# A change to a kernel

A Trainium2 kernel in Tile. Each change is traced through the code before it is run; then its result is given, and at the end why.

## The inputs

The reference program's inputs, by name, type and shape:

~~~text
x: float32 [2, 1024, 256]
ctx_1024: float32 [2, 77, 256]
L0_attn_Wq: float32 [256, 1024]
L0_attn_Wk: float32 [256, 1024]
L0_attn_Wv: float32 [256, 1024]
L0_attn_Wo: float32 [1024, 256]
L0_attn_W_feat: float32 [64, 128]
L0_xattn_Wq: float32 [256, 256]
L0_xattn_Wk: float32 [256, 256]
L0_xattn_Wv: float32 [256, 256]
L0_xattn_lambda_q1: float32 [8]
L0_xattn_lambda_q2: float32 [8]
L0_xattn_lambda_k1: float32 [8]
L0_xattn_lambda_k2: float32 [8]
L0_ffn_gate_w: float32 [16, 256]
L0_ffn_e_bias: float32 [16]
L0_ffn_gate_proj: float32 [16, 128, 256]
L0_ffn_up_proj: float32 [16, 128, 256]
L0_ffn_down_proj: float32 [16, 256, 128]
L0_ffn_shared_gate_w: float32 [128, 256]
L0_ffn_shared_up_w: float32 [128, 256]
L0_ffn_shared_down_w: float32 [256, 128]
~~~

## The kernel

This version passes the check below. Parts that the changes do not touch are left out, as marked.

~~~python
import math
from contextlib import ExitStack
import concourse.bass as bass
import concourse.tile as tile
from concourse import mybir
from concourse.bass import ts
from concourse.masks import make_identity
from concourse._compat import with_exitstack
FP = mybir.dt.float32
FR = mybir.dt.float32r
BF = mybir.dt.bfloat16
HP = mybir.dt.float16
I32 = mybir.dt.int32
U32 = mybir.dt.uint32
AF = mybir.ActivationFunctionType
ALU = mybir.AluOpType
AX = mybir.AxisListType
P = 128
B, T, D = 2, 1024, 256
BLK = 512
NBLK = B * T // BLK
BPB = T // BLK
NT = BLK // P
KC = D // P
H, HD, NF = 16, 64, 128
NPAIR = H // 2
QP = 2
EPS_DEN = 1e-6
NCTX = 77
XH, XHALF, XDH = 16, 8, 16
LAMBDA_INIT = 0.8
NSTK, SR, SH = 8, 32, 4
VCH = -(-XH // 2 * NCTX // P)
VLAST = XH // 2 * NCTX - (VCH - 1) * P
XU = 2
VHD = 3
NE, INTER = 16, 128
TOP_K = 4
GROUPS = ((0, 3), (3, 4))
TMAX = max((b - a) * NT for a, b in GROUPS)
NG, EPG = 4, 4
TOPK_GROUP, SCALING = 2, 2.5
LN_EPS = 1e-5
NTAB = SH + VCH * VHD + P + 2 * TMAX
FMAX = 3.4028234663852886e38
def bc(ap, shape):
    return ap.to_broadcast(shape)
def halves(h):
    return slice(h * HD, (h + 1) * HD), slice((1 - h) * HD, (2 - h) * HD)
@with_exitstack
def decoder_layer(
    ctx: ExitStack,
    tc: tile.TileContext,
    x, xT, ctxT,
    a_wq, a_wk, a_wv, a_wo, a_wf,
    x_wqT, x_wkT, x_wvT, lq1, lq2, lk1, lk2,
# ... lines 57 to 59 left out
):
    nc = tc.nc
    PSUM = bass.MemoryType.PSUM
    const = ctx.enter_context(tc.tile_pool(name="const", bufs=1))
    psum = ctx.enter_context(tc.tile_pool(name="psum", bufs=2, space=PSUM))
    BANKS = {"pj": 2, "nm": 2, "x": 4}
    PS = {
        "pj": "pv ppq ppk pfqp pfkpT pat pk pxg py",
        "nm": "pn pS pyT po pgu",
        "x": "s pkx pvx pt pq pd pxo pl pgs pso pc ptok",
    }
    PS = {n: tag for tag, names in PS.items() for n in names.split()}
    def ps(shape, name):
        tag = PS[name]
        return psum.tile(shape, FP, tag=tag, name=name, bufs=BANKS[tag])
    xs = [const.tile([P, NT, D], FP, name=f"xs{i}") for i in range(NBLK)]
    ident = const.tile([P, P], FP, name="ident")
    make_identity(nc, ident)
    causal = const.tile([P, P], FP, name="causal")
    nc.gpsimd.memset(causal, 1.0)
    nc.gpsimd.affine_select(
        out=causal, in_=causal, pattern=[[1, P]], compare_op=ALU.is_ge,
        fill=0.0, base=0, channel_multiplier=-1,
    )
    lnf = const.tile([P, 1], FP, name="lnf")
    nc.gpsimd.memset(lnf, -0.5 * math.log(NF))
    mhalf = const.tile([P, NT], FP, name="mhalf")
    nc.gpsimd.memset(mhalf, -0.5)
    before = const.tile([P, NE, NE], FP, name="before")
# ... lines 89 to 93 left out
    tab = const.tile([P, NTAB], FP, name="tab")
    nc.sync.dma_start(out=tab, in_=tables)
    own = tab[:, 0:SH]
    vown = tab[:, SH : SH + VCH * VHD].rearrange("p (c h) -> p c h", h=VHD)
    at = SH + VCH * VHD
    col, thr = tab[:, at : at + P], tab[:, at + P : at + P + TMAX]
    tokf = tab[:, at + P + TMAX :]
    tok = const.tile([P, TMAX], HP, name="tok")
    nc.vector.tensor_copy(tok, tokf)
    ones = const.tile([P, P], BF, name="ones")
    nc.gpsimd.memset(ones, 1.0)
    tri = const.tile([P, P], BF, name="tri")
# ... lines 106 to 110 left out
    bias = const.tile([P, NE], FP, name="bias")
    lam4 = const.tile([P, 4, XHALF], FP, name="lam4")
# ... lines 113 to 115 left out
    def split(hi, lo, src):
        nc.vector.tensor_copy(hi, src)
        nc.gpsimd.tensor_tensor(lo, src, hi.bitcast(FP), ALU.subtract)
    def mm3(out, terms):
        passes = []
        for (lh, ll), (rh, rl) in terms:
            passes += [(lh, rh), (lh, rl), (ll, rh)]
        for n, (l, r) in enumerate(passes):
            nc.tensor.matmul(
                out, l, r, start=(n == 0), stop=(n == len(passes) - 1)
            )
    def layernorm(xb, n, who):
        mv = stats.tile([P, n, 2], FP, tag=f"mv{who}", name="mv")
        for t in range(n):
            st = stats.tile([P, 6], FP, tag=f"st{who}", name="st")
            nc.vector.bn_stats(st, xb[:, t, :])
            nc.vector.bn_aggr(mv[:, t, :], st)
        ve = stats.tile([P, n], FP, tag=f"ve{who}", name="ve")
        nc.vector.tensor_scalar(ve, mv[:, :, 1], LN_EPS, None, ALU.add)
        rstd = stats.tile([P, n], FP, tag=f"rstd{who}", name="rstd")
        nc.gpsimd.tensor_tensor(rstd, ve, mhalf[:, 0:n], ALU.pow)
        shift = stats.tile([P, n], FP, tag=f"shift{who}", name="shift")
        nc.vector.scalar_tensor_tensor(
            shift, mv[:, :, 0], -1.0, rstd, ALU.mult, ALU.mult
        )
        for t in range(n):
            nc.scalar.activation(
                xb[:, t, :], xb[:, t, :], AF.Identity,
                scale=rstd[:, t : t + 1], bias=shift[:, t : t + 1],
            )
    stats = ctx.enter_context(tc.tile_pool(name="st", bufs=2))
    w2 = ctx.enter_context(tc.tile_pool(name="w2", bufs=1))
    pb = ctx.enter_context(tc.tile_pool(name="pb", bufs=2))
    dram = ctx.enter_context(
        tc.tile_pool(name="dram", bufs=1, space=bass.MemoryType.DRAM)
    )
    p1 = ExitStack()
    w1 = p1.enter_context(tc.tile_pool(name="w1", bufs=1))
    pa = p1.enter_context(tc.tile_pool(name="pa", bufs=2))
    ph = p1.enter_context(tc.tile_pool(name="ph", bufs=3))
    wf_raw = w1.tile([P, NF], FP, name="wf_raw")
    nc.sync.dma_start(out=wf_raw[0:HD, :], in_=a_wf)
    nc.sync.dma_start(out=wf_raw[HD:P, :], in_=a_wf)
    wf = []
    for h in range(2):
        mine, other = halves(h)
        w = w1.tile([P, NF], FP, name=f"wf{h}")
        nc.vector.tensor_copy(w[mine, :], wf_raw[mine, :])
        nc.gpsimd.memset(w[other, :], -0.5)
        wf.append(w)
    def load_xT(i):
        h = pa.tile([P, KC, BLK], FR, tag="xTh", name=f"xTh{i}", bufs=1)
        l = pa.tile([P, KC, BLK], FR, tag="xTl", name=f"xTl{i}", bufs=1)
        for kc in range(KC):
            raw = pa.tile([P, BLK], FP, tag="raw", name=f"xraw{i}", bufs=2)
            nc.sync.dma_start(out=raw, in_=xT[ts(kc, P), ts(i, BLK)])
            split(h[:, kc, :], l[:, kc, :], raw)
        return h, l
    def load_x(i):
        nc.sync.dma_start(
            out=xs[i], in_=x[ts(i, BLK), :].rearrange("(t p) d -> p t d", p=P)
        )
    def load_w(src, rows, cols, shape, tag, name, bufs):
        raw = pa.tile(shape, FP, tag="raw", name=f"{name}r", bufs=2)
        nc.sync.dma_start(
            out=raw, in_=src[rows, cols].rearrange("(c p) n -> p c n", p=P)
        )
        h = pa.tile(shape, FR, tag=f"{tag}h", name=f"{name}h", bufs=bufs)
        l = pa.tile(shape, FR, tag=f"{tag}l", name=f"{name}l", bufs=bufs)
        split(h, l, raw)
        return h, l
    def values(xTb, wvh):
        vx = pa.tile([P, NT, 2 * QP, HD + 1], FP, tag="vx", name="vx")
        nc.gpsimd.memset(vx[:, :, :, HD : HD + 1], 1.0)
        for c2 in range(NT // 2):
            pv = ps([P, 2, 2 * QP * HD], "pv")
            for cc in range(2):
                c = 2 * c2 + cc
                mm3(pv[:, cc, :], [
                    ((xTb[0][:, kc, ts(c, P)], xTb[1][:, kc, ts(c, P)]),
                     (wvh[0][:, kc, :], wvh[1][:, kc, :])) for kc in range(KC)
                ])
            nc.scalar.copy(
                vx[:, ts(c2, 2), :, 0:HD], pv.rearrange("p c (h d) -> p c h d", d=HD)
            )
        return vx
    def stacks(xTb, w, nm):
        pp = ps([P, BLK], f"pp{nm}")
        mm3(pp, [((w[0][:, kc, :], w[1][:, kc, :]),
                  (xTb[0][:, kc, :], xTb[1][:, kc, :])) for kc in range(KC)])
        out = []
        for h in range(2):
            mine, other = halves(h)
            s = pa.tile([P, BLK], FP, tag="st", name=f"{nm}s{h}", bufs=6)
            nc.scalar.copy(s[mine, :], pp[mine, :])
            nc.scalar.activation(s[other, :], pp[mine, :], AF.Square)
            out.append(s)
        return out
    def feature(s, h, nm):
        pf = ps([P, BLK], f"pf{nm}")
        nc.tensor.matmul(pf, wf[h], s, start=True, stop=True)
        f = ph.tile([P, BLK], FP, tag=nm, name=nm, bufs=4 if nm == "qp" else 2)
        nc.scalar.activation(f, pf, AF.Exp, bias=lnf)
        return f
    def inside(qp, kpT, last):
        pat = ps([P, NT, P], "pat")
        for c in range(NT):
            nc.tensor.matmul(
                pat[:, c, :], kpT[:, ts(c, P)], qp[:, ts(c, P)], start=True, stop=True
            )
        at = ph.tile([P, NT, P], FP, tag="at", name="at", bufs=2)
        nc.vector.scalar_tensor_tensor(
            at, pat, FMAX, bc(causal.unsqueeze(1), [P, NT, P]), ALU.min, ALU.mult
        )
        n = NT - 1 if last else NT
        pk = ps([P, NT, NF], "pk")
        for c in range(n):
            nc.tensor.transpose(pk[:, c, :], kpT[:, ts(c, P)], ident)
        kp = ph.tile([P, NT, NF], FP, tag="kp", name="kp", bufs=2)
        nc.scalar.copy(kp[:, 0:n, :], pk[:, 0:n, :])
        return at, kp
    state = [None] * NPAIR
    def outputs(pr, first, last, qps, ats, kps, vx, yTh, yTl):
        hp = pr % QP
        y = pa.tile([P, NT, 2 * HD], FP, tag="y", name="y", bufs=1)
        for c2 in range(NT // 2):
            pn = ps([P, 2, 2, HD + 1], "pn")
            for cc in range(2):
                c = 2 * c2 + cc
                S = None if first and c == 0 else state[pr]
                if not (last and c == NT - 1):
                    pS = ps([P, 2, HD + 1], "pS")
                    for h in range(2):
                        nc.tensor.matmul(
                            pS[:, h, :], kps[h][:, c, :], vx[:, c, 2 * hp + h, :],
                            start=True, stop=True,
                        )
                    kept = {"tag": f"S{pr}", "bufs": 1} if c == NT - 1 else {"tag": "S"}
                    Sn = pa.tile([P, 2, HD + 1], FP, name=f"S{pr}", **kept)
                    if S is None:
                        nc.vector.tensor_copy(Sn, pS)
                    else:
                        nc.vector.tensor_tensor(Sn, pS, S, ALU.add)
                    state[pr] = Sn
                for h in range(2):
                    nc.tensor.matmul(
                        pn[:, cc, h, :], ats[h][:, c, :], vx[:, c, 2 * hp + h, :],
                        start=True, stop=(S is None),
                    )
                    if S is not None:
                        nc.tensor.matmul(
                            pn[:, cc, h, :], qps[h][:, ts(c, P)], S[:, h, :],
                            start=False, stop=True,
                        )
            den = stats.tile([P, 2, 2], FP, tag="den", name="den")
            nc.vector.tensor_scalar(den, pn[:, :, :, HD], EPS_DEN, None, ALU.add)
            rec = stats.tile([P, 2, 2], FP, tag="rec", name="rec")
            nc.vector.reciprocal(rec, den)
            nc.vector.tensor_tensor(
                y[:, ts(c2, 2), :].rearrange("p c (h d) -> p c h d", h=2),
                pn[:, :, :, 0:HD],
                bc(rec.unsqueeze(3), [P, 2, 2, HD]),
                ALU.mult,
            )
        return y
    def turned(pr, y, yTh, yTl):
        hp = pr % QP
        pyT = ps([P, NT, P], "pyT")
        for c in range(NT):
            nc.tensor.transpose(pyT[:, c, :], y[:, c, :], ident)
        pyT = pyT.rearrange("p c t -> p (c t)")
        nc.scalar.copy(yTh[:, hp, :], pyT)
        nc.vector.tensor_tensor(
            yTl[:, hp, :], pyT, yTh[:, hp, :].bitcast(FP), ALU.subtract
        )
    def projected(i, qt, yTh, yTl):
        woh = load_w(a_wo, ts(qt, QP * P), ALL, [P, QP, D], "wo", f"wo{qt}", 1)
        for t2 in range(NT // 2):
            po = ps([P, 2, D], "po")
            for tt in range(2):
                t = 2 * t2 + tt
                mm3(po[:, tt, :], [
                    ((yTh[:, hp, ts(t, P)], yTl[:, hp, ts(t, P)]),
                     (woh[0][:, hp, :], woh[1][:, hp, :]))
                    for hp in range(QP)
                ])
            nc.vector.tensor_tensor(
                xs[i][:, ts(t2, 2), :], po, xs[i][:, ts(t2, 2), :], ALU.add
            )
        if qt == NPAIR // QP - 1:
            layernorm(xs[i], NT, "a")
    ALL = slice(0, D)
    def attention():
        made = {}
        def first_part(i, pr):
            if pr == 0:
                made["x"] = load_xT(i)
                load_x(i)
            wqk = [
                load_w(w, ALL, ts(pr, P), [P, KC, P], f"w{nm}", f"w{nm}{pr}", 2)
                for w, nm in ((a_wq, "q"), (a_wk, "k"))
            ]
            made["stacks"] = [
                stacks(made["x"], w, nm) for w, nm in zip(wqk, ("q", "k"))
            ]
            if pr % QP == 0:
                qt = pr // QP
                wvh = load_w(
                    a_wv, ALL, ts(qt, QP * P), [P, KC, QP * P], "wv", f"wv{qt}", 1
                )
                made["vx"] = values(made["x"], wvh)
        order = [(i, pr) for i in range(NBLK) for pr in range(NPAIR)]
        first_part(*order[0])
        behind = None
        for n, (i, pr) in enumerate(order):
            first = i % BPB == 0
            last = i % BPB == BPB - 1
            (qst, kst), vx = made["stacks"], made["vx"]
            feats = [
                (feature(qst[h], h, "qp"), feature(kst[h], h, "kpT")) for h in range(2)
            ]
            if behind is not None:
                turned(*behind[1])
                if behind[0] is not None:
                    projected(*behind[0])
            ats, kps = zip(*[inside(*feats[h], last) for h in range(2)])
            if n + 1 < len(order):
                first_part(*order[n + 1])
            if pr % QP == 0:
                yTh = pa.tile([P, QP, BLK], FR, tag="yTh", name="yTh", bufs=1)
                yTl = pa.tile([P, QP, BLK], FR, tag="yTl", name="yTl", bufs=1)
            y = outputs(
                pr, first, last, [f[0] for f in feats], ats, kps, vx, yTh, yTl
            )
            done = (i, pr // QP, yTh, yTl) if pr % QP == QP - 1 else None
            behind = (done, (pr, y, yTh, yTl))
            yield i
        turned(*behind[1])
        projected(*behind[0])
    def load2(src, n, name):
        t = w2.tile([P, KC, n], FP, name=name)
        nc.sync.dma_start(out=t, in_=src.rearrange("(kc p) n -> p kc n", p=P))
        return t
    def cross_weights():
        xwq = w2.tile([P, KC, D], FP, name="xwq")
        nc.sync.dma_start(out=xwq, in_=x_wqT.rearrange("(kc p) n -> p kc n", p=P))
        lprod = w2.tile([P, 2, XHALF], FP, name="lprod")
        nc.vector.tensor_tensor(lprod, lam4[:, 0:2, :], lam4[:, 2:4, :], ALU.mult)
        lsum = w2.tile([P, 2], FP, name="lsum")
        nc.vector.tensor_reduce(lsum, lprod, AX.X, ALU.add)
        lexp = w2.tile([P, 2], FP, name="lexp")
        nc.scalar.activation(lexp, lsum, AF.Exp)
        nlam = w2.tile([P, 1], FP, name="nlam")
        nc.vector.tensor_scalar(
            nlam, lexp[:, 1:2], lexp[:, 0:1], LAMBDA_INIT, ALU.subtract, ALU.subtract
        )
        return xwq, nlam
    def context(b):
        cT = pb.tile([P, KC, NCTX], FP, tag="cT", name="cT", bufs=1)
        nc.sync.dma_start(out=cT, in_=ctxT[b].rearrange("(kc p) n -> p kc n", p=P))
        xwk = pb.tile([P, KC, D], FP, tag="e", name="xwk")
        nc.sync.dma_start(out=xwk, in_=x_wkT.rearrange("(kc p) n -> p kc n", p=P))
        kq = pb.tile([P, 2, 2, NCTX], FP, tag="t2", name="kq")
# ... lines 379 to 387 left out
        kdr = dram.tile([2, 2, P, NCTX], FP, name=f"kdr{b}")
# ... lines 389 to 392 left out
        kst = pb.tile([P, NSTK, NCTX], FP, tag="e", name="kst")
# ... lines 394 to 398 left out
        kd = w2.tile([P, NSTK, SH, NCTX], FR, tag="kd", name=f"kd{b}")
# ... lines 400 to 404 left out
        xwv = pb.tile([P, KC, D], FP, tag="e", name="xwv")
        nc.sync.dma_start(out=xwv, in_=x_wvT.rearrange("(kc p) n -> p kc n", p=P))
        pv = ps([NCTX, D], "pvx")
        for kc in range(KC):
# ... lines 409 to 411 left out
        vc = pb.tile([NCTX, D], FP, tag="t2", name="vc")
        nc.scalar.copy(vc, pv)
        vdr = dram.tile([2, XH // 2 * NCTX, XDH], FP, name=f"vdr{b}")
# ... lines 415 to 419 left out
        vf = pb.tile([P, 2, VCH, XDH], FP, tag="vf", name="vf", bufs=1)
# ... lines 421 to 429 left out
        vbd = w2.tile([P, 2, VCH, VHD, XDH], FP, tag="vbd", name=f"vbd{b}")
# ... lines 431 to 440 left out
    def transposed(xb, nm):
        xT_ = pb.tile([P, KC, XU * P], FP, tag="xa", name=nm)
        pt = ps([P, KC, XU, P], "pt")
        for kc in range(KC):
            for t in range(XU):
                nc.tensor.transpose(pt[:, kc, t, :], xb[:, t, ts(kc, P)], ident)
        nc.scalar.copy(xT_, pt.rearrange("p k t n -> p k (t n)"))
        return xT_
    def mm(out, terms):
        for n, (l, r) in enumerate(terms):
            nc.tensor.matmul(out, l, r, start=(n == 0), stop=(n == len(terms) - 1))
    SCALE = 1.0 / math.sqrt(XHALF)
    def cross_queries(i, u, xwq):
        x1 = transposed(xs[i][:, ts(u, XU), :], "x1")
        n = XU * P
        qx = pb.tile([P, 2, 2, n], FP, tag="e", name="qx")
# ... lines 457 to 461 left out
        qdr = dram.tile([2, 2, P, n], FP, name=f"qdr{i}{u}")
# ... lines 463 to 466 left out
        qst = pb.tile([P, NSTK, n], FR, tag="qst", name="qst", bufs=2)
# ... lines 468 to 473 left out
    def cross_weigh(qst, g, kd, nlam):
        e = pb.tile([P, XH, NCTX], FP, tag="e", name="e")
        mx = stats.tile([P, XH], FP, tag="mx", name="mx")
        for m in range(NSTK // 2):
            s = ps([P, SH, NCTX], "s")
            nc.tensor.matmul(
                s, qst[:, g * NSTK // 2 + m, :], kd[:, g * NSTK // 2 + m],
                start=True, stop=True,
            )
            hs = ts(m, SH)
            nc.vector.tensor_reduce(mx[:, hs], s, AX.X, ALU.max)
            nc.vector.tensor_tensor(
                e[:, hs, :], s, bc(mx[:, hs].unsqueeze(2), [P, SH, NCTX]), ALU.subtract
            )
        nc.scalar.activation(e, e, AF.Exp, scale=SCALE)
        den = stats.tile([P, XH], FP, tag="xden", name="xden")
        nc.vector.tensor_reduce(den, e, AX.X, ALU.add)
        r = stats.tile([P, XH], FP, tag="xr", name="xr", bufs=3)
        nc.vector.reciprocal(r, den)
        r2 = r.rearrange("p (h s) -> p h s", s=2)
        c = stats.tile([P, XH // 2], FP, tag="xc", name="xc")
        nc.vector.scalar_tensor_tensor(
            c, r2[:, :, 1], nlam, den.rearrange("p (h s) -> p h s", s=2)[:, :, 0],
            ALU.mult, ALU.mult,
        )
        e2 = e.rearrange("p (h s) n -> p h s n", s=2)
        d = pb.tile([P, XH // 2, NCTX], FP, tag="d", name="d")
        n = XH // 4
        for h in range(n):
            nc.vector.scalar_tensor_tensor(
                d[:, h, :], e2[:, h, 1, :], c[:, h : h + 1], e2[:, h, 0, :],
                ALU.mult, ALU.add,
            )
        nc.gpsimd.tensor_tensor(
            d[:, n:], e2[:, n:, 1, :], bc(c[:, n:].unsqueeze(2), [P, XH // 2 - n, NCTX]),
            ALU.mult,
        )
        nc.gpsimd.tensor_tensor(d[:, n:], d[:, n:], e2[:, n:, 0, :], ALU.add)
        return d.rearrange("p h n -> p (h n)"), r2[:, :, 0]
    def cross_out(i, t, g, d, r, vbd):
        parts = []
        for c0, c1 in ((0, 4), (4, VCH)):
            pd = ps([P, 4, P], "pd")
            dT = pb.tile([P, 4, P], FP, tag="t2", name="dT")
            rows = P if c1 < VCH else VLAST
            for c in range(c0, c1):
                nc.tensor.transpose(
                    pd[0:rows, c - c0, :], d[:, c * P : c * P + rows], ident
                )
            nc.scalar.copy(dT[0:rows, 0 : c1 - c0, :], pd[0:rows, 0 : c1 - c0, :])
            parts += [(c, rows, dT[0:rows, c - c0, :]) for c in range(c0, c1)]
        po = ps([P, XH // 2 * XDH], "pxo")
        for c, rows, dTc in parts:
            h0 = c * P // NCTX
            nh = (c * P + rows - 1) // NCTX - h0 + 1
            nc.tensor.matmul(
                po[:, h0 * XDH : (h0 + nh) * XDH], dTc,
                vbd[0:rows, g, c, 0:nh, :].rearrange("p h d -> p (h d)"),
                start=(c == 0), stop=(c == VCH - 1), skip_group_check=True,
            )
        o = stats.tile([P, XH // 2, XDH], FP, tag="xo", name="xo")
        nc.vector.tensor_tensor(
            o, po.rearrange("p (h d) -> p h d", d=XDH),
            bc(r.unsqueeze(2), [P, XH // 2, XDH]), ALU.mult,
        )
        xb = xs[i][:, t, ts(g, XH // 2 * XDH)]
        nc.vector.tensor_tensor(xb, o.rearrange("p h d -> p (h d)"), xb, ALU.add)
    def moe_weights(pool):
        gw = pool.tile([P, KC, NE], FP, name="gw")
        nc.sync.dma_start(out=gw, in_=gate_wT.rearrange("(kc p) n -> p kc n", p=P))
        sh = pool.tile([P, 3, D], FP, name="sh")
        for kc in range(KC):
            nc.sync.dma_start(out=sh[:, kc, 0:INTER], in_=sgT[ts(kc, P), :])
            nc.sync.dma_start(out=sh[:, kc, INTER:D], in_=suT[ts(kc, P), :])
        nc.sync.dma_start(out=sh[:, KC, :], in_=sdT)
        return gw, sh
    def rank(val, n, tag):
        other = bc(val.unsqueeze(2), [P, XU, n, n])
        mine = bc(val.unsqueeze(3), [P, XU, n, n])
        eq = pb.tile([P, XU, n, n], FP, tag="t2", name="eq")
        gt = pb.tile([P, XU, n, n], FP, tag="t2", name="gt")
        nc.vector.tensor_tensor(eq, other, mine, ALU.is_equal)
        nc.vector.tensor_tensor(
            eq, eq, bc(before[:, 0:n, 0:n].unsqueeze(1), [P, XU, n, n]), ALU.mult
        )
        nc.vector.tensor_tensor(gt, other, mine, ALU.is_gt)
        nc.vector.tensor_tensor(gt, gt, eq, ALU.add)
        rk = stats.tile([P, XU, n], FP, tag=tag, name=tag)
        nc.vector.tensor_reduce(rk, gt, AX.X, ALU.add)
        return rk
    def route(i, u, gw, shared, batch):
        xb = xs[i][:, ts(u, XU), :]
        at = (i - batch["block"]) * NT + u * XU
        made = {}
        def logits():
            layernorm(xb, XU, "x")
            nc.sync.dma_start(
                out=batch["x2"][ts(at // XU, XU * P), :].rearrange("(t p) d -> p t d", p=P),
                in_=xb,
            )
            x2 = transposed(xb, "x2")
            pl = ps([P, XU, NE], "pl")
            for t in range(XU):
                mm(pl[:, t, :], [(x2[:, kc, ts(t, P)], gw[:, kc, :]) for kc in range(KC)])
            made["x2"], made["pl"] = x2, pl
        def ranks():
            pl = made["pl"]
            sc = stats.tile([P, XU, NE], FP, tag="sc", name="sc")
            nc.scalar.activation(sc, pl, AF.Exp, scale=-1.0)
            nc.vector.tensor_scalar(sc, sc, 1.0, None, ALU.add)
            nc.vector.reciprocal(sc, sc)
            v = stats.tile([P, XU, NE], FP, tag="v", name="v")
            nc.vector.tensor_tensor(v, sc, bc(bias.unsqueeze(1), [P, XU, NE]), ALU.add)
            NTG = XU * NG
            vp = v.rearrange("p t (g a b) -> p (t g) a b", g=NG, b=2)
            mm = stats.tile([P, NTG, 2, 2], FP, tag="mm", name="mm")
            nc.vector.tensor_tensor(mm[:, :, 0, :], vp[:, :, :, 0], vp[:, :, :, 1], ALU.max)
            nc.vector.tensor_tensor(mm[:, :, 1, :], vp[:, :, :, 0], vp[:, :, :, 1], ALU.min)
            tops = stats.tile([P, 3, NTG], FP, tag="tops", name="tops")
# ... lines 593 to 596 left out
            gs = stats.tile([P, XU, NG], FP, tag="gs", name="gs")
# ... lines 598 to 601 left out
            gmask = stats.tile([P, XU, NG], FP, tag="gmask", name="gmask")
            nc.vector.tensor_scalar(gmask, grk, float(TOPK_GROUP), None, ALU.is_lt)
            tmp = stats.tile([P, XU, NE], FP, tag="tmp", name="tmp")
# ... lines 605 to 614 left out
            ws = stats.tile([P, XU], FP, tag="ws", name="ws")
            nc.vector.tensor_reduce(ws, w, AX.X, ALU.add)
            nc.vector.tensor_scalar(ws, ws, 1e-20, None, ALU.add)
            wr = stats.tile([P, XU], FP, tag="wr", name="wr")
# ... lines 619 to 622 left out
            nc.vector.tensor_scalar(
                batch["sel"][:, tsl, :], erk, float(TOP_K), None, ALU.is_lt
            )
        def shared_expert():
            x2 = made["x2"]
            n = XU * P
            pg = ps([P, 2, n], "pgs")
            for g in range(2):
                mm(pg[:, g, :], [(shared[:, kc, ts(g, P)], x2[:, kc, :])
                                 for kc in range(KC)])
            hid = gated(pg[:, 0, :], pg[:, 1, :], pb, "s", [P, n])
            po = ps([P, XU, D], "pso")
            for t in range(XU):
                mm(po[:, t, :], [(hid[:, ts(t, P)], shared[:, KC, :])])
            nc.vector.scalar_tensor_tensor(xb, po, 0.5, xb, ALU.mult, ALU.add)
        return [logits, shared_expert, ranks]
    def gated(g, u, pool, tag, shape, bufs=1):
        th = pool.tile(shape, FP, tag=f"{tag}th", name=f"{tag}th", bufs=bufs)
        nc.scalar.activation(th, g, AF.Tanh, scale=0.5)
        nc.vector.scalar_tensor_tensor(th, th, 1.0, g, ALU.add, ALU.mult)
        nc.vector.tensor_tensor(th, th, u, ALU.mult)
        return th
    def new_group(b):
        n = (GROUPS[b][1] - GROUPS[b][0]) * NT
        slots = n * TOP_K + NE
        return {
            "block": GROUPS[b][0], "n": n, "slots": slots,
            "x2": dram.tile([n * P, D], FP, name=f"x2d{b}"),
            "y": dram.tile([slots * P, D], FP, name=f"yd{b}"),
            "w": pb.tile([P, n, NE], FP, tag=f"bw{b}", name="bw", bufs=1),
            "rank": pb.tile([P, n, NE], FP, tag=f"brank{b}", name="brank", bufs=1),
            "sel": pb.tile([P, n, NE], BF, tag=f"bsel{b}", name="bsel", bufs=1),
        }
    def dispatch(batch):
        sel, erk = batch["sel"], batch["rank"]
        n, slots = batch["n"], batch["slots"]
        pc = ps([P, n + 1, NE], "pc")
        nc.tensor.matmul(
            pc[:, 0:n, :], tri, sel, start=True, stop=False, skip_group_check=True
# ... lines 662 to 672 left out
        cmp = pb.tile([P, NE, n], FP, tag="t2", name="dcmp")
# ... lines 674 to 677 left out
        nt = stats.tile([P, NE], FP, tag="nt", name="nt")
        nc.vector.tensor_reduce(nt, cmp, AX.X, ALU.add)
        bf = pb.tile([P, NE, NE], FP, tag="t2", name="dbf")
# ... lines 681 to 683 left out
        t0 = stats.tile([P, NE], FP, tag="t0", name="t0")
        nc.vector.tensor_reduce(t0, bf, AX.X, ALU.add)
        t1 = stats.tile([P, NE], FP, tag="t1", name="t1")
        nc.vector.tensor_tensor(t1, t0, nt, ALU.add)
        ec = pb.tile([1, slots, NE], FP, tag="e", name="dec")
# ... lines 689 to 692 left out
        ef = stats.tile([1, slots], FP, tag="ef", name="ef")
        nc.vector.tensor_reduce(ef, ec, AX.X, ALU.add)
        ei = pb.tile([1, slots], I32, tag="ei", name="ei")
# ... lines 696 to 699 left out
        pos = pb.tile([P, n, NE], FP, tag="dpos", name="dpos", bufs=1)
# ... lines 701 to 704 left out
        oh = pb.tile([P, n, NE], FP, tag="doh", name="doh", bufs=1)
        pw = pb.tile([P, n, NE], FP, tag="dpw", name="dpw", bufs=1)
        slot = pb.tile([P, TOP_K, n], FP, tag="dslot", name="dslot", bufs=1)
        wk = pb.tile([P, TOP_K, n], FP, tag="dwk", name="dwk")
# ... lines 709 to 714 left out
        si = pb.tile([P, TOP_K, n], I32, tag="dsi", name="dsi")
        nc.vector.tensor_copy(si, slot)
        batch["slot"] = si
        sd = pb.tile([P, TOP_K, n], I32, tag="dsd", name="dsd", bufs=1)
        nc.vector.tensor_scalar(sd, si, 7, None, ALU.arith_shift_right)
        sf = pb.tile([P, TOP_K, n], FP, tag="dsf", name="dsf", bufs=1)
        nc.vector.tensor_copy(sf, sd)
        sj = pb.tile([P, TOP_K, n], FP, tag="dsj", name="dsj", bufs=1)
# ... lines 723 to 726 left out
        for k in range(TOP_K):
            for t0_ in range(0, n, NT):
                tt = slice(t0_, t0_ + NT)
                oj = pb.tile([P, NT, P], HP, tag="doj", name="doj")
                nc.vector.tensor_tensor(
                    oj, bc(col.unsqueeze(1), [P, NT, P]),
                    bc(sj[:, k, tt].unsqueeze(2), [P, NT, P]), ALU.is_equal,
                )
                om = pb.tile([P, NT, slots], HP, tag="dom", name="dom")
                nc.vector.tensor_tensor(
                    om, bc(col[:, 0:slots].unsqueeze(1), [P, NT, slots]),
                    bc(sf[:, k, tt].unsqueeze(2), [P, NT, slots]), ALU.is_equal,
                )
                nc.gpsimd.tensor_tensor(
                    om, om, bc(tok[:, tt].unsqueeze(2), [P, NT, slots]), ALU.mult
                )
                for t in range(NT):
                    nc.tensor.matmul(
                        pt, oj[:, t, :], om[:, t, :],
                        start=(k + t0_ + t == 0),
                        stop=(k == TOP_K - 1 and t0_ + t == n - 1),
                    )
        ti = pb.tile([P, slots], I32, tag="dti", name="dti")
        nc.vector.tensor_copy(ti, pt)
        batch["token"] = ti
    def combine(batch):
        for t in range(batch["n"]):
            i, ti = batch["block"] + t // NT, t % NT
            xb = xs[i][:, ti : ti + 1, :]
            for k in range(TOP_K):
                yk = pe.tile([P, D], FP, tag="yk", name="yk", bufs=8)
                nc.gpsimd.indirect_dma_start(
                    out=yk, out_offset=None, in_=batch["y"],
                    in_offset=bass.IndirectOffsetOnAxis(
                        ap=batch["slot"].bitcast(U32)[:, k, t : t + 1], axis=0
                    ),
                )
                nc.vector.scalar_tensor_tensor(
                    xb[:, 0, :], yk, batch["wk"][:, k, t : t + 1], xb[:, 0, :],
                    ALU.mult, ALU.add,
                )
            layernorm(xb, 1, "c")
            nc.sync.dma_start(out=out[ts(i * NT + ti, P), :], in_=xb[:, 0, :])
            yield
    def cross(i, ctxb, batch):
        kd, vbd = ctxb
        def weigh(u, n):
            if n == 0:
                qsts[u] = cross_queries(i, u, xwq)
                return
            t, g = u * XU + (n - 1) // 2, (n - 1) % 2
            d, r = cross_weigh(qsts[u][:, :, ts(t % XU, P)], g, kd, nlam)
            waiting[u].append(lambda: cross_out(i, t, g, d, r, vbd))
        def units():
            unit = [stages(u) for u in range(NT // XU)]
            for u in unit:
                next(u)
                yield
            lag = 1
            for n in range(20):
                for j, u in enumerate(unit):
                    if n >= j * lag and next(u, None) is not None:
                        yield
        def stages(u):
            weigh(u, 0)
            yield True
            for n in range(1, 1 + 2 * XU):
                weigh(u, n)
                if len(waiting[u]) > 1:
                    waiting[u].pop(0)()
                yield True
            waiting[u].pop(0)()
            yield True
            for part in route(i, u, gw, shared, batch):
                part()
                yield True
        qsts, waiting = {}, ([], [])
        yield from units()
    def experts(batch):
        xgs, xts, hids, gus, dns, regs = {}, {}, {}, {}, {}, {}
        def gather(s):
            xg = pe.tile([P, 2, D], FP, tag="xg", name="xg", bufs=4)
            for j in range(2):
                nc.gpsimd.indirect_dma_start(
                    out=xg[:, j, :], out_offset=None, in_=batch["x2"],
                    in_offset=bass.IndirectOffsetOnAxis(
                        ap=batch["token"].bitcast(U32)[:, 2 * s + j : 2 * s + j + 1],
                        axis=0,
                    ),
                )
            xgs[s] = xg
        def turn(s):
            xg = xgs.pop(s)
            px = ps([P, 2, KC, P], "pxg")
            for j in range(2):
                for kc in range(KC):
                    nc.tensor.transpose(px[:, j, kc, :], xg[:, j, ts(kc, P)], ident)
            xts[s] = pe.tile([P, 2, KC, P], FP, tag="xgT", name="xgT", bufs=3)
            nc.scalar.copy(xts[s], px)
        def load(s):
# ... lines 827 to 833 left out
            for j in range(2):
                r = regs[s // EL][2 * (s % EL) + j]
                gu = pe.tile([P, KC, D], FP, tag="gu", name="gu", bufs=12)
# ... lines 837 to 840 left out
                dn = pe.tile([P, D], FP, tag="dn", name="dn", bufs=12)
# ... lines 842 to 846 left out
        def up(s):
            xT_, gu = xts.pop(s), gus.pop(s)
            pg = ps([P, 2, 2, P], "pgu")
            for j in range(2):
                for h in range(2):
                    mm(pg[:, h, j, :], [(gu[j][:, kc, ts(h, INTER)], xT_[:, j, kc, :])
                                        for kc in range(KC)])
            hids[s] = gated(pg[:, 0], pg[:, 1], pe, "e", [P, 2, P], 2)
        def down(s):
            hid, dn = hids.pop(s), dns.pop(s)
            py = ps([P, 2, D], "py")
            for j in range(2):
                mm(py[:, j, :], [(hid[:, j, :], dn[j])])
            y = pe.tile([P, 2, D], FP, tag="ey", name="ey", bufs=3)
            nc.scalar.copy(y, py)
            nc.sync.dma_start(
                out=batch["y"][ts(s, 2 * P), :].rearrange("(j p) d -> p j d", p=P), in_=y
            )
        EL = 4
        n = batch["slots"] // 2
        for s in range(n + 4):
            for stage, ahead in ((load, 0), (gather, 0), (turn, 2), (up, 3), (down, 4)):
                if 0 <= s - ahead < n:
                    stage(s - ahead)
            yield
    def behind(i):
        if i % BPB == 0:
            made["ctx"] = context(i // BPB)
        b = [i < g[1] for g in GROUPS].index(True)
        yield from cross(i, made["ctx"], groups[b])
        if i == GROUPS[b][1] - 1:
            dispatch(groups[b])
            moe.append(experts(groups[b]))
            moe.append(combine(groups[b]))
            yield
    def step(work, due):
        while due >= 1 and work:
            if next(work[0], work) is work:
                work.pop(0)
            else:
                due -= 1
        return due if work else 0.0
    made, moe, side = {}, [], []
    main = attention()
    due = 0.0
    for i in range(NBLK):
        if i == 1:
            xwq, nlam = cross_weights()
            gw, shared = moe_weights(w2)
            groups = [new_group(b) for b in range(len(GROUPS))]
        if i > 0:
            side.append(behind(i - 1))
        for _ in range(NPAIR):
            next(main)
            due = step(side, due + 2.5)
    next(main, None)
    p1.close()
    step(side, 100)
    pe = ctx.enter_context(tc.tile_pool(name="pe", bufs=2))
    side.append(behind(NBLK - 1))
    due = 0.0
    while side:
        step(side, 1)
        due = step(moe, due + 1.2)
    last, rest = moe[-2:], moe[:-2]
    due = 0.0
    while last:
        step(last, 1)
        due = step(rest, due + 1)
_ATTN = ["L0_attn_Wq", "L0_attn_Wk", "L0_attn_Wv", "L0_attn_Wo", "L0_attn_W_feat"]
_LAM = [f"L0_xattn_lambda_{s}" for s in ("q1", "q2", "k1", "k2")]
def kernel(**inputs):
# ... lines 919 to 922 left out
    x = a["x"].reshape(B * T, D)
    args = {"x": x, "xT": x.T, "ctxT": a["ctx_1024"].transpose(0, 2, 1)}
    for n in _ATTN:
        args[n] = a[n]
# ... lines 927 to 950 left out
    for name, v in args.items():
        v = np.ascontiguousarray(v)
        arrays[f"in_{name}"] = v
        aps.append(
            nc.dram_tensor(
# ... lines 956 to 958 left out
    aps.append(nc.dram_tensor("out_0", (B * T, D), FP, kind="ExternalOutput").ap())
# ... lines 960 to 964 left out
~~~

## The check

Each version is built for the chip and then run in the instruction-level simulator with its race detector on. The run must end, and the outputs must be finite and agree with the reference within bounds. A version can fail by a data race, a semaphore race, a deadlock, NaN or inf, wrong values, a read of memory that it has not written, or a refusal by the build. The simulator fills memory that was never written with NaN and refuses most reads of bytes that still belong to an earlier tile. Tile gives a tile its slot at its first write; tiles of one tag take their slots in the order in which the code first writes them, while other ready work may be reordered; a deadlock over slots is found when the kernel is built. The race detector takes semaphore waits and drains, with what follows from them, as order. Queue order serves between TensorE's matmuls and transposes, except in the row-tile case below; on another engine it does not order a compute instruction's write after an earlier compute instruction's read, whatever the distance. It also counts as data races, when nothing orders them, two engines on one PSUM bank and 32-partition quadrant, reads included; two matmuls from different row tiles of one tiling mode into one bank and quadrant; and two Pool instructions in which different Q7 cores both read or both write the same 16 partitions, the cores being counted from each operand's start partition. A wait on an engine's compute instruction covers its earlier compute instructions. Most reads of SBUF or PSUM bytes last written under another tensor's name are refused, padding included.

## Change 1, to the kernel above

~~~diff
--- before.py
+++ after.py
@@ -17,10 +17,11 @@
 AX = mybir.AxisListType
 P = 128
 B, T, D = 2, 1024, 256
-BLK = 512
-NBLK = B * T // BLK
-BPB = T // BLK
-NT = BLK // P
+ROW = T // P
+SIZES = (4, 4, 4, 2, 2)
+STARTS = [sum(SIZES[:i]) for i in range(len(SIZES))]
+NBLK = len(SIZES)
+NT = max(SIZES)
 KC = D // P
 H, HD, NF = 16, 64, 128
 NPAIR = H // 2
@@ -36,8 +37,8 @@
 VHD = 3
 NE, INTER = 16, 128
 TOP_K = 4
-GROUPS = ((0, 3), (3, 4))
-TMAX = max((b - a) * NT for a, b in GROUPS)
+GROUPS = ((0, 3), (3, 5))
+TMAX = max(sum(SIZES[a:b]) for a, b in GROUPS)
 NG, EPG = 4, 4
 TOPK_GROUP, SCALING = 2, 2.5
 LN_EPS = 1e-5
@@ -72,7 +73,7 @@
     def ps(shape, name):
         tag = PS[name]
         return psum.tile(shape, FP, tag=tag, name=name, bufs=BANKS[tag])
-    xs = [const.tile([P, NT, D], FP, name=f"xs{i}") for i in range(NBLK)]
+    xs = [const.tile([P, n, D], FP, name=f"xs{i}") for i, n in enumerate(SIZES)]
     ident = const.tile([P, P], FP, name="ident")
     make_identity(nc, ident)
     causal = const.tile([P, P], FP, name="causal")
@@ -163,17 +164,20 @@
         nc.vector.tensor_copy(w[mine, :], wf_raw[mine, :])
         nc.gpsimd.memset(w[other, :], -0.5)
         wf.append(w)
+    def tokens(i):
+        return slice(STARTS[i] * P, (STARTS[i] + SIZES[i]) * P)
     def load_xT(i):
-        h = pa.tile([P, KC, BLK], FR, tag="xTh", name=f"xTh{i}", bufs=1)
-        l = pa.tile([P, KC, BLK], FR, tag="xTl", name=f"xTl{i}", bufs=1)
+        n = SIZES[i] * P
+        h = pa.tile([P, KC, n], FR, tag="xTh", name=f"xTh{i}", bufs=1)
+        l = pa.tile([P, KC, n], FR, tag="xTl", name=f"xTl{i}", bufs=1)
         for kc in range(KC):
-            raw = pa.tile([P, BLK], FP, tag="raw", name=f"xraw{i}", bufs=2)
-            nc.sync.dma_start(out=raw, in_=xT[ts(kc, P), ts(i, BLK)])
+            raw = pa.tile([P, n], FP, tag="raw", name=f"xraw{i}", bufs=2)
+            nc.sync.dma_start(out=raw, in_=xT[ts(kc, P), tokens(i)])
             split(h[:, kc, :], l[:, kc, :], raw)
         return h, l
     def load_x(i):
         nc.sync.dma_start(
-            out=xs[i], in_=x[ts(i, BLK), :].rearrange("(t p) d -> p t d", p=P)
+            out=xs[i], in_=x[tokens(i), :].rearrange("(t p) d -> p t d", p=P)
         )
     def load_w(src, rows, cols, shape, tag, name, bufs):
         raw = pa.tile(shape, FP, tag="raw", name=f"{name}r", bufs=2)
@@ -184,10 +188,10 @@
         l = pa.tile(shape, FR, tag=f"{tag}l", name=f"{name}l", bufs=bufs)
         split(h, l, raw)
         return h, l
-    def values(xTb, wvh):
-        vx = pa.tile([P, NT, 2 * QP, HD + 1], FP, tag="vx", name="vx")
+    def values(xTb, wvh, nt):
+        vx = pa.tile([P, nt, 2 * QP, HD + 1], FP, tag="vx", name="vx")
         nc.gpsimd.memset(vx[:, :, :, HD : HD + 1], 1.0)
-        for c2 in range(NT // 2):
+        for c2 in range(nt // 2):
             pv = ps([P, 2, 2 * QP * HD], "pv")
             for cc in range(2):
                 c = 2 * c2 + cc
@@ -199,58 +203,58 @@
                 vx[:, ts(c2, 2), :, 0:HD], pv.rearrange("p c (h d) -> p c h d", d=HD)
             )
         return vx
-    def stacks(xTb, w, nm):
-        pp = ps([P, BLK], f"pp{nm}")
+    def stacks(xTb, w, nm, n):
+        pp = ps([P, n], f"pp{nm}")
         mm3(pp, [((w[0][:, kc, :], w[1][:, kc, :]),
                   (xTb[0][:, kc, :], xTb[1][:, kc, :])) for kc in range(KC)])
         out = []
         for h in range(2):
             mine, other = halves(h)
-            s = pa.tile([P, BLK], FP, tag="st", name=f"{nm}s{h}", bufs=6)
+            s = pa.tile([P, n], FP, tag="st", name=f"{nm}s{h}", bufs=6)
             nc.scalar.copy(s[mine, :], pp[mine, :])
             nc.scalar.activation(s[other, :], pp[mine, :], AF.Square)
             out.append(s)
         return out
-    def feature(s, h, nm):
-        pf = ps([P, BLK], f"pf{nm}")
+    def feature(s, h, nm, n):
+        pf = ps([P, n], f"pf{nm}")
         nc.tensor.matmul(pf, wf[h], s, start=True, stop=True)
-        f = ph.tile([P, BLK], FP, tag=nm, name=nm, bufs=4 if nm == "qp" else 2)
+        f = ph.tile([P, n], FP, tag=nm, name=nm, bufs=4 if nm == "qp" else 2)
         nc.scalar.activation(f, pf, AF.Exp, bias=lnf)
         return f
-    def inside(qp, kpT, last):
-        pat = ps([P, NT, P], "pat")
-        for c in range(NT):
+    def inside(qp, kpT, last, nt):
+        pat = ps([P, nt, P], "pat")
+        for c in range(nt):
             nc.tensor.matmul(
                 pat[:, c, :], kpT[:, ts(c, P)], qp[:, ts(c, P)], start=True, stop=True
             )
-        at = ph.tile([P, NT, P], FP, tag="at", name="at", bufs=2)
+        at = ph.tile([P, nt, P], FP, tag="at", name="at", bufs=2)
         nc.vector.scalar_tensor_tensor(
-            at, pat, FMAX, bc(causal.unsqueeze(1), [P, NT, P]), ALU.min, ALU.mult
-        )
-        n = NT - 1 if last else NT
-        pk = ps([P, NT, NF], "pk")
+            at, pat, FMAX, bc(causal.unsqueeze(1), [P, nt, P]), ALU.min, ALU.mult
+        )
+        n = nt - 1 if last else nt
+        pk = ps([P, nt, NF], "pk")
         for c in range(n):
             nc.tensor.transpose(pk[:, c, :], kpT[:, ts(c, P)], ident)
-        kp = ph.tile([P, NT, NF], FP, tag="kp", name="kp", bufs=2)
+        kp = ph.tile([P, nt, NF], FP, tag="kp", name="kp", bufs=2)
         nc.scalar.copy(kp[:, 0:n, :], pk[:, 0:n, :])
         return at, kp
     state = [None] * NPAIR
-    def outputs(pr, first, last, qps, ats, kps, vx, yTh, yTl):
+    def outputs(pr, first, last, qps, ats, kps, vx, nt):
         hp = pr % QP
-        y = pa.tile([P, NT, 2 * HD], FP, tag="y", name="y", bufs=1)
-        for c2 in range(NT // 2):
+        y = pa.tile([P, nt, 2 * HD], FP, tag="y", name="y", bufs=1)
+        for c2 in range(nt // 2):
             pn = ps([P, 2, 2, HD + 1], "pn")
             for cc in range(2):
                 c = 2 * c2 + cc
                 S = None if first and c == 0 else state[pr]
-                if not (last and c == NT - 1):
+                if not (last and c == nt - 1):
                     pS = ps([P, 2, HD + 1], "pS")
                     for h in range(2):
                         nc.tensor.matmul(
                             pS[:, h, :], kps[h][:, c, :], vx[:, c, 2 * hp + h, :],
                             start=True, stop=True,
                         )
-                    kept = {"tag": f"S{pr}", "bufs": 1} if c == NT - 1 else {"tag": "S"}
+                    kept = {"tag": f"S{pr}", "bufs": 1} if c == nt - 1 else {"tag": "S"}
                     Sn = pa.tile([P, 2, HD + 1], FP, name=f"S{pr}", **kept)
                     if S is None:
                         nc.vector.tensor_copy(Sn, pS)
@@ -278,10 +282,10 @@
                 ALU.mult,
             )
         return y
-    def turned(pr, y, yTh, yTl):
+    def turned(pr, y, yTh, yTl, nt):
         hp = pr % QP
-        pyT = ps([P, NT, P], "pyT")
-        for c in range(NT):
+        pyT = ps([P, nt, P], "pyT")
+        for c in range(nt):
             nc.tensor.transpose(pyT[:, c, :], y[:, c, :], ident)
         pyT = pyT.rearrange("p c t -> p (c t)")
         nc.scalar.copy(yTh[:, hp, :], pyT)
@@ -290,7 +294,7 @@
         )
     def projected(i, qt, yTh, yTl):
         woh = load_w(a_wo, ts(qt, QP * P), ALL, [P, QP, D], "wo", f"wo{qt}", 1)
-        for t2 in range(NT // 2):
+        for t2 in range(SIZES[i] // 2):
             po = ps([P, 2, D], "po")
             for tt in range(2):
                 t = 2 * t2 + tt
@@ -303,7 +307,7 @@
                 xs[i][:, ts(t2, 2), :], po, xs[i][:, ts(t2, 2), :], ALU.add
             )
         if qt == NPAIR // QP - 1:
-            layernorm(xs[i], NT, "a")
+            layernorm(xs[i], SIZES[i], "a")
     ALL = slice(0, D)
     def attention():
         made = {}
@@ -316,39 +320,41 @@
                 for w, nm in ((a_wq, "q"), (a_wk, "k"))
             ]
             made["stacks"] = [
-                stacks(made["x"], w, nm) for w, nm in zip(wqk, ("q", "k"))
+                stacks(made["x"], w, nm, SIZES[i] * P) for w, nm in zip(wqk, ("q", "k"))
             ]
             if pr % QP == 0:
                 qt = pr // QP
                 wvh = load_w(
                     a_wv, ALL, ts(qt, QP * P), [P, KC, QP * P], "wv", f"wv{qt}", 1
                 )
-                made["vx"] = values(made["x"], wvh)
+                made["vx"] = values(made["x"], wvh, SIZES[i])
         order = [(i, pr) for i in range(NBLK) for pr in range(NPAIR)]
         first_part(*order[0])
         behind = None
         for n, (i, pr) in enumerate(order):
-            first = i % BPB == 0
-            last = i % BPB == BPB - 1
+            nt = SIZES[i]
+            first = STARTS[i] % ROW == 0
+            last = (STARTS[i] + nt) % ROW == 0
             (qst, kst), vx = made["stacks"], made["vx"]
             feats = [
-                (feature(qst[h], h, "qp"), feature(kst[h], h, "kpT")) for h in range(2)
+                (feature(qst[h], h, "qp", nt * P), feature(kst[h], h, "kpT", nt * P))
+                for h in range(2)
             ]
             if behind is not None:
                 turned(*behind[1])
                 if behind[0] is not None:
                     projected(*behind[0])
-            ats, kps = zip(*[inside(*feats[h], last) for h in range(2)])
+            ats, kps = zip(*[inside(*feats[h], last, nt) for h in range(2)])
             if n + 1 < len(order):
                 first_part(*order[n + 1])
             if pr % QP == 0:
-                yTh = pa.tile([P, QP, BLK], FR, tag="yTh", name="yTh", bufs=1)
-                yTl = pa.tile([P, QP, BLK], FR, tag="yTl", name="yTl", bufs=1)
+                yTh = pa.tile([P, QP, nt * P], FR, tag="yTh", name="yTh", bufs=1)
+                yTl = pa.tile([P, QP, nt * P], FR, tag="yTl", name="yTl", bufs=1)
             y = outputs(
-                pr, first, last, [f[0] for f in feats], ats, kps, vx, yTh, yTl
+                pr, first, last, [f[0] for f in feats], ats, kps, vx, nt
             )
             done = (i, pr // QP, yTh, yTl) if pr % QP == QP - 1 else None
-            behind = (done, (pr, y, yTh, yTl))
+            behind = (done, (pr, y, yTh, yTl, nt))
             yield i
         turned(*behind[1])
         projected(*behind[0])
@@ -563,7 +569,7 @@
         return rk
     def route(i, u, gw, shared, batch):
         xb = xs[i][:, ts(u, XU), :]
-        at = (i - batch["block"]) * NT + u * XU
+        at = STARTS[i] - batch["tile"] + u * XU
         made = {}
         def logits():
             layernorm(xb, XU, "x")
@@ -643,10 +649,10 @@
         nc.vector.tensor_tensor(th, th, u, ALU.mult)
         return th
     def new_group(b):
-        n = (GROUPS[b][1] - GROUPS[b][0]) * NT
+        n = sum(SIZES[slice(*GROUPS[b])])
         slots = n * TOP_K + NE
         return {
-            "block": GROUPS[b][0], "n": n, "slots": slots,
+            "tile": STARTS[GROUPS[b][0]], "n": n, "slots": slots,
             "x2": dram.tile([n * P, D], FP, name=f"x2d{b}"),
             "y": dram.tile([slots * P, D], FP, name=f"yd{b}"),
             "w": pb.tile([P, n, NE], FP, tag=f"bw{b}", name="bw", bufs=1),
@@ -751,7 +757,9 @@
         batch["token"] = ti
     def combine(batch):
         for t in range(batch["n"]):
-            i, ti = batch["block"] + t // NT, t % NT
+            at = batch["tile"] + t
+            i = max(j for j in range(NBLK) if STARTS[j] <= at)
+            ti = at - STARTS[i]
             xb = xs[i][:, ti : ti + 1, :]
             for k in range(TOP_K):
                 yk = pe.tile([P, D], FP, tag="yk", name="yk", bufs=8)
@@ -766,7 +774,7 @@
                     ALU.mult, ALU.add,
                 )
             layernorm(xb, 1, "c")
-            nc.sync.dma_start(out=out[ts(i * NT + ti, P), :], in_=xb[:, 0, :])
+            nc.sync.dma_start(out=out[ts(at, P), :], in_=xb[:, 0, :])
             yield
     def cross(i, ctxb, batch):
         kd, vbd = ctxb
@@ -778,7 +786,7 @@
             d, r = cross_weigh(qsts[u][:, :, ts(t % XU, P)], g, kd, nlam)
             waiting[u].append(lambda: cross_out(i, t, g, d, r, vbd))
         def units():
-            unit = [stages(u) for u in range(NT // XU)]
+            unit = [stages(u) for u in range(SIZES[i] // XU)]
             for u in unit:
                 next(u)
                 yield
@@ -800,7 +808,7 @@
             for part in route(i, u, gw, shared, batch):
                 part()
                 yield True
-        qsts, waiting = {}, ([], [])
+        qsts, waiting = {}, [[] for _ in range(SIZES[i] // XU)]
         yield from units()
     def experts(batch):
         xgs, xts, hids, gus, dns, regs = {}, {}, {}, {}, {}, {}
@@ -870,8 +878,8 @@
                     stage(s - ahead)
             yield
     def behind(i):
-        if i % BPB == 0:
-            made["ctx"] = context(i // BPB)
+        if STARTS[i] % ROW == 0:
+            made["ctx"] = context(STARTS[i] // ROW)
         b = [i < g[1] for g in GROUPS].index(True)
         yield from cross(i, made["ctx"], groups[b])
         if i == GROUPS[b][1] - 1:
@@ -907,7 +915,7 @@
     due = 0.0
     while side:
         step(side, 1)
-        due = step(moe, due + 1.2)
+        due = step(moe, due + 3)
     last, rest = moe[-2:], moe[:-2]
     due = 0.0
     while last:
~~~

### Trace

1. The hunks, in order.
   - Constants: `BLK`, `BPB` go; `ROW`=8, `SIZES`=(4,4,4,2,2), `STARTS`, `NBLK`=5, `NT`=4 come.
   - `GROUPS`=((0,3),(3,5)), `TMAX` summed from sizes.
   - `xs[i]` is shaped [P, n, D] per block.
   - `tokens(i)`, `load_xT`, `load_x`: per-block widths in tags `xTh`, `xTl`, `raw`.
   - `values`, `stacks`, `feature`, `inside`, `outputs`, `turned` take `nt` or `n`, `projected` uses `SIZES[i]`; tags `vx`, `st`, `qp`, `kpT`, `at`, `kp`, `y`, `S`, `S{pr}` and PSUM tags `pj`, `nm` hold smaller tiles.
   - `attention`: new `first`, `last`; `yTh`/`yTl` widths; `outputs` loses two arguments and `turned` gains one.
   - `route`, `new_group`, `combine`: tile offsets replace block offsets.
   - `cross`: unit count and `waiting` per block. `behind`: context by `STARTS`.
   - The tail pace goes from 1.2 to 3.

2. Constants. `STARTS` = 0, 4, 8, 12, 14. `TMAX` = max(12, 4) = 12, previously max(3·4, 1·4) = 12, so `NTAB` and the table columns are unchanged. Group 1 covers tiles 12 to 15, as block 3 did before. Do removed names survive in printed code? No printed line after the diff uses `BLK`, `BPB` or `batch["block"]`. `NT` remains, in `mhalf` (width 4) and `dispatch` (`range(0, n, NT)`, with n = 12 or 4, both multiples of 4). The left-out parts of `dispatch`, `kernel` and `route` cannot be examined.

3. Loads. Block 3: `tokens(3)` = 1536:1792, block 4 = 1792:2048; `xs[3]` is [P,2,256] and the rearranged source is (2 128) rows. Both match. `raw` is [P,256] there, `h[:, kc, :]` is 256 wide, and both kc halves are written before use. A smaller tile in a slot sized for the largest reads only its own bytes.

4. `first` and `last`. i=0: start 0, first. i=1: (4+4)%8=0, last. i=2: 8%8=0, first. i=3: 12%8=4 and 14%8=6, neither. i=4: 14%8=6 is not first, 16%8=0 is last. A middle block that is neither is new, so the state chain needs following.

5. The state, pr=0. Block 2, c=0: `S` is None, `Sn` in tag `S` by copy; c=1,2 in tag `S`; c=3 in `S0`. Block 3, c=0: `state[0]` is the `S0` tile of block 2; `Sn` (tag `S`) = pS + S; the `pn` matmuls read the old `S0`. Then c=1 = nt-1: `kept` names tag `S0`, `bufs=1`, and `tensor_tensor(Sn, pS, S, ALU.add)` has as `S` the c=0 tile, in tag `S`. Does the new `S0` tile need a slot whose release lies behind itself? The old `S0` tile's readers are the c=0 add and the two c=0 `pn` matmuls, all earlier in the code and needing nothing from the new tile. The release precedes the new write, with no cycle. The smallest size is 2, so the add at c = nt-1 never reads the tile it replaces.

6. PSUM tag `nm` there, two slots: first writes are pS(c=0), pn, pS(c=1). The third takes the slot of pS(c=0), freed once the c=0 add has read it. That add needs only a tag `S` slot of two, whose earlier readers are past. Block 4: c=0 writes tag `S`, c=1 skips the state and reads it. The right sum reaches every tile 8 to 15.

7. `inside` in block 4: n = 1, one transpose, `kp[:, 0:1, :]` copied. `outputs` reads `kps[h][:, c, :]` only where `not (last and c == nt - 1)`, hence c=0 alone. No unwritten byte is read. In block 3 n=2 and both are written.

8. Call shapes. `outputs(..., kps, vx, nt)` fits its eight parameters. `behind` carries `(pr, y, yTh, yTl, nt)` and `turned` takes five. Across a block boundary (n=32, i=4) the tuple holds block 3's nt, and `projected` uses `SIZES[3]`; both refer to the old block. `yTh` with one slot is first written in `turned`; the `projected` of the previous quarter is issued before that. PSUM tiles shrink: `pp` [P,256] is 1 KiB, `pat` and `pk` [P,2,128] are 1 KiB, each within one bank. The Trainium skill gives a bank as 2 KiB per partition, 512 fp32.

9. Are the side blocks early or late? At i=4 `behind(3)` is appended, then `next(main)` runs n=32, which issues `projected` and `layernorm` for block 3 before `step(side)`. The writer of `xs[3]` precedes its readers. `behind(0)` yields 2 + 2·8 = 18 of 20 steps; `behind(2)` 19 with dispatch, and experts are only appended to `moe`. `behind(3)` yields 1 + 8 = 9 in 20; i == 4 is false for it, so it does no dispatch. After 40 calls `next(main, None)` runs the last `turned` and `projected`, then `p1.close()` and `pe` are reached. `moe` is not stepped earlier, so `pe` exists when it is used.

10. `cross` with one unit: `range(20)` covers its 8 remaining yields; `waiting` has one list and u=0 only. For i<3 it has two. `made["ctx"]` is built at i=0 and i=2 with index 0 and 1, and blocks 3 and 4 reuse index 1.

11. `route` offsets. i=3: 12-12+0=0; i=4: 14-12+0=2, so `ts(at // XU, 256)` covers rows 0:256 and 256:512 of the 512-row `x2`. Group 0: 0, 2, 4, 6, 8, 10. Each is written once and all precede `dispatch`.

12. `combine`. Group 1, t=0: at=12, i=3, ti=0; t=2: at=14, i=4, ti=0; t=3: ti=1. Group 0, t=11: at=11, i=2, ti=3. Output rows `ts(at, P)` cover 0 to 15 once.

13. Tail counts. `behind(4)` yields 1+8+1 = 10, then ends on the 11th trip: 33 steps of `moe`. `experts` of group 0: slots 64, n=32, 36 yields, so 3 remain. Could `moe[-2:]` then pick wrongly, or `rest` be left unfinished? The list still has four entries; `last` is group 1's pair. Its 20+4 yields give about 25 trips; `rest` needs 3+12 = 15. It finishes. The previous pace left about 24 of `rest` for 25 trips, so this leaves more margin.

14. Slots in that overlap. At group 0's s=33, dn tiles of 29, 30, 31 are open (6) while group 1 adds 2 per trip: 8, 8, 8 of 12. `xg` has one open from the old group and at most three from the new, within four as they are paired trip by trip: after group 1's s=0, xg 31 and 0 are open, then 31 is turned. `gu` peaks near 6 to 8. The faster pace beside `cross` uses `pj` and `nm`, whereas `cross`, `route` and `dispatch` use tag `x`; no shared PSUM slot links them.

15. Space: no tag grows; `xs` still totals 16 tiles of [P, D].

16. Weighing. No fault appears in the printed lines. The riskiest new access is the rewrite of `S{pr}` in block 3, closed by `S` at c=1 being the tag `S` tile from c=0 with all old readers earlier. What remains open is a left-out line that uses a removed name. The forecast is a pass.

Verdict before the run: it passes the check (chance of passing: 88 in 100).

### Result

The version passed the check.

## Why change 1 passed

A near version produced NaN or inf:

~~~text
output 0 (2, 1024, 256): relative error nan (under 2e-2 is asked for); farthest at (1, 384, 0): nan for -0.5698845982551575; 32768 of 524288 elements are not finite
~~~

From that version to this one:

~~~diff
--- before.py
+++ after.py
@@ -916,5 +916,5 @@
     while side:
         step(side, 1)
-        due = step(moe, due + 2)
+        due = step(moe, due + 3)
     last, rest = moe[-2:], moe[:-2]
     due = 0.0
~~~

The easiest place to break was the tail pace. `SIZES` makes the last block two tiles, so `range(SIZES[i] // XU)` gives `behind(4)` one unit. It yields 1+8+1 = 10 times, and `while side` makes 11 trips.

Group 0's `experts` (36 yields) starts in those trips, and its `combine` (12) waits behind it in `moe`. Whatever is left goes to `rest`, which gets one step per trip of `while last`. That loop makes 25 trips: 20 yields of `experts`, 4 of `combine`, and one to finish. Nothing drains `rest` after that loop.

With `due + 3`, 33 steps run in the first loop, leaving 3+12 = 15 for 25 trips.

The near version's `due + 2` runs 22, leaving 14+12 = 26 for 25. By this count the last `combine` trip of group 0, t=11, is never emitted, so its rows of `out` are never written.

The message agrees: `(1, 384, 0)` is row 1408, the start of tile 11, and 32768 = 128·256 elements is exactly one tile. The rule comes from the code; the NaN fill of unwritten memory is the check's.

The earlier kernel's `due + 1.2` had 20 trips, about 24 steps, leaving about 24 for 25. Kept here, it would give 13 steps and leave 35 (not run).

On a chip. No chip run of this version is shown, and a pass in the simulator leaves that open.

The trace in hindsight. The forecast was right. Step 13 decided it: it asked whether `rest` could be "left unfinished" and counted 33 steps, 3+12 = 15 remaining and about 25 trips, all of which recount correctly. It did not spell out that a shortfall silently drops output tiles. The riskiest place named in step 16, the `S{pr}` rewrite, was sound but was not what the near version broke on; the thinner margin was the tail pace. One detail is false: step 1 lists the tags `S` and `S{pr}` among those that hold smaller tiles, but `Sn` stays `[P, 2, HD + 1]`; no later step rests on it. The pass settles, for the simulator, the doubt left in step 2 about unprinted lines using removed names, and the slot reasoning of steps 5, 6 and 14. Step 2 had left the unprinted `dispatch`, `kernel` and `route` lines unexamined.

To carry over. When a change alters how many trips a loop makes that also paces generator work, recount the steps left for the final loop: work still in `rest` when `last` empties is never emitted, and its output rows stay unwritten.
